# A change to a kernel

A Trainium2 kernel in raw Bass. Each change is traced through the code before it is run; then its result is given, and at the end why.

## The inputs

The reference program's inputs, by name, type and shape:

~~~text
L0_attn_x: float32 [8, 512, 128]
L0_attn_Wq: float32 [128, 128]
L0_attn_bq: float32 [128]
L0_attn_Wdown: float32 [128, 32]
L0_attn_bdown: float32 [32]
L0_attn_Wup: float32 [32, 256]
L0_attn_bup: float32 [256]
L0_attn_Wout: float32 [128, 128]
L0_attn_bout: float32 [128]
L0_ffn_ln1_weight: float32 [128]
L0_ffn_ln1_bias: float32 [128]
L0_ffn_ln2_weight: float32 [128]
L0_ffn_ln2_bias: float32 [128]
L0_ffn_qkv_weight: float32 [192, 128]
L0_ffn_proj_weight: float32 [128, 128]
L0_ffn_router_weight: float32 [128, 8]
L0_ffn_moe_w1: float32 [8, 128, 256]
L0_ffn_moe_w2: float32 [8, 256, 128]
~~~

## The kernel

This version passes the check below. Parts that the changes do not touch are left out, as marked.

~~~python
from contextlib import ExitStack
import numpy as np
import concourse.bass as bass
from concourse import mybir
F32 = mybir.dt.float32
BF16 = mybir.dt.bfloat16
U32 = mybir.dt.uint32
ALU = mybir.AluOpType
ACT = mybir.ActivationFunctionType
AX_X = mybir.AxisListType.X
P = 128
S, T, D = 8, 512, 128
TT = T // P
NT = S * TT
H, HD = 16, 8
LAT = 32
G, QH = 4, 4
GW = (QH + 2) * HD
QKV = G * GW
E, FF, TOPK = 8, 256, 2
FH = FF // P
CAP = int(np.ceil(S * T * TOPK / E * 1.25))
CT = CAP // P
SLOTS = E * CAP
EPS = 1e-5
SCALE = float(1.0 / np.sqrt(np.float32(HD)))
NEG = -3.0e38
CHUNK = S // 2
HELPED_QK = range(2, 7)
HELPED_PV = range(2, 6)
SUMMED_QK, QK_TILES = (0, 1, 2, 7), 2
BUSY, FEW_TILES = range(2, 6), 2
BANKS = 4
def build(nc, x, wq, bq, wdown, bdown, wupk, wupv, wout, bout, ln1w, ln1b, ln2w, ln2b,
          wqkv, wproj, wrouter, w1, w2, cos, sin, identf, ones1, tri, allones, rev8, ebase, dump, out):
    slots_d = nc.dram_tensor("slot_rows", (SLOTS + S * T * TOPK, D), F32, kind="Internal").ap()
    expert_d = nc.dram_tensor("expert_rows", (SLOTS, D), F32, kind="Internal").ap()
    with ExitStack() as ctx:
        def sb(name, shape, dt=F32):
            return ctx.enter_context(nc.sbuf_tensor(name, shape, dt))
        def ps(name, shape, dt=F32):
            return ctx.enter_context(nc.psum_tensor(name, shape, dt))
        def sem(name):
            return ctx.enter_context(nc.semaphore(name))
        def room(of, at, *shape):
            n = int(np.prod(shape))
            names = [f"a{k}" for k in range(len(shape))]
            return of[:, at:at + n].rearrange(f"p ({' '.join(names)}) -> p {' '.join(names)}", **dict(zip(names, shape)))
# ... lines 49 to 55 left out
        C = {n: sb("c_" + n, sizes[n], BF16 if n in ("tri", "allones") else F32) for n in given}
        xn_all = sb("xn_all", [P, S, TT, D])
        qkv_all = sb("qkv_all", [P, S, TT * QKV])
# ... lines 59 to 63 left out
        prod = sb("prod", [P, 6 * H * H * HD])
        prodA, prodB, prodC = (room(prod, i * 2 * H * H * HD, 2, H * H * HD) for i in range(3))
        score = sb("score", [P, 2, TT * H * H])
# ... lines 67 to 89 left out
        w1_sb = room(flat, 7 * CAP, 2, FF)
        w2_sb = room(flat, 7 * CAP + 2 * FF, 2, FH, D)
        value_buf = [prodB[:, 0, :], prodB[:, 1, :], prodC[:, 0, :], prodC[:, 1, :]]
        help_buf = qkv_all[:].rearrange("p s c -> p (s c)")[:, 0:H * H * HD]
        yg = room(flat, 0, S, TT, TOPK, D)
        gb = room(flat, 9216, 2, TT, D)
        xr = prodA.rearrange("p l (s a d) -> p (l s) a d", a=TT, d=D)
        aoT = sb("aoT", [P, T])
        UNIT = S * (S + 1) // 2 * QH * HD
        def from_key(kind, par, t):
            first = (t * S - t * (t - 1) // 2) * QH * HD
            return room(prod, (2 * kind + par) * 2 * UNIT, 2, UNIT)[:, :, first:first + (S - t) * QH * HD]
# ... lines 102 to 117 left out
        bank = [ps(f"bank{i}", [P, T]) for i in range(8)]
# ... lines 119 to 128 left out
        W = {n: sem(n) for n in names}
# ... lines 130 to 132 left out
        def ev(half, par):
            return 2 * half + par
        def after(half, par):
            return (half, 1) if par == 0 else (half + 1, 0)
        def wait_past(eng, name, count):
            if not isinstance(count, int) or count > 0:
                eng.wait_ge(W[name] if isinstance(name, str) else name, count)
# ... lines 140 to 152 left out
        def in_pairs(eng, body, last=S):
            body(0, 0, False)
            body(0, 1, False)
            with eng.Fori(1, last // 2) as half:
                for par in range(2):
                    body(half, par, True)
        n_consts = 16 * len(given)
        chunks = [(i, min(T, CAP - i)) for i in range(0, CAP, T)]
        PARTS = 3 + 3 * FH + 3
        def fourth(eng, first, expert, attention):
            def with_experts(half, par):
                first(half + 2, par)
                expert(half, 0)
                expert(half, 1)
                attention(half + 2, par)
            for s in (0, 1):
                first(s, s)
                attention(s, s)
            with_experts(0, 0)
            with eng.Fori(0, E // 4 - 1) as j:
                with_experts(2 * j + 1, 1)
                with_experts(2 * j + 2, 0)
            with_experts(E // 2 - 1, 1)
            for s in (S - 2, S - 1):
                first(s, s % 2)
                attention(s, s % 2)
        def few(s):
            return TT if isinstance(s, int) and s not in BUSY else FEW_TILES
        def help_before(s, helped):
            return min(max(s - helped.start, 0), len(helped)) if isinstance(s, int) else s - helped.start
        def value_products(eng, half, par, lg):
            at = (2 * par + lg) * GW + (QH + 1) * HD
            for t in range(S):
                i = eng.tensor_tensor(from_key(1, par, t)[:, lg].rearrange("p (s q d) -> p s q d", q=QH, d=HD), sc2[:, lg, t, t:S, :].unsqueeze(3).broadcast_to([P, S - t, QH, HD]),
                                      qkv_t[:, t, half, at:at + HD].unsqueeze(1).unsqueeze(1).broadcast_to([P, S - t, QH, HD]), ALU.mult)
            return i
        def qk_product(eng, dst, s, sp, a):
            at = slice(a * D, (a + 1) * D)
            return eng.tensor_tensor(dst.rearrange("p (h g d) -> p h g d", h=H, g=H),
                                     q_all[:, s, at].rearrange("p (h d) -> p h d", d=HD).unsqueeze(2).broadcast_to([P, H, H, HD]),
                                     k_all[:, s, at].rearrange("p (g d) -> p g d", d=HD).unsqueeze(1).broadcast_to([P, H, H, HD]), ALU.mult)
        def qk_product_wide(eng, dst, s, sp, a):
            at = slice(a * D, (a + 1) * D)
            return eng.tensor_tensor(dst.rearrange("p (d h g) -> p d h g", h=H, g=H),
                                     q_all[:, s, at].rearrange("p (h d) -> p d h", d=HD).unsqueeze(3).broadcast_to([P, HD, H, H]),
                                     k_all[:, s, at].rearrange("p (g d) -> p d g", d=HD).unsqueeze(2).broadcast_to([P, HD, H, H]), ALU.mult)
        def pv_product(eng, s, sp, a):
            return eng.tensor_tensor(value_buf[a].rearrange("p (g h d) -> p g h d", g=H, h=H),
                                     score[:, sp, a * H * H:(a + 1) * H * H].rearrange("p (h g) -> p g h", g=H).unsqueeze(3)
                                     .broadcast_to([P, H, H, HD]),
                                     v_all[:, s, a * D:(a + 1) * D].rearrange("p (d g) -> p g d", g=H).unsqueeze(2)
                                     .broadcast_to([P, H, H, HD]), ALU.mult)
        @block.sync
        def _(sp):
            for s in range(S):
                sp.dma_start(xn_all[:, s], x[s].rearrange("(a p) d -> p a d", p=P)).then_inc(x_in[s // CHUNK], 16)
            for n, src in given.items():
                sp.dma_start(C[n][:], src).then_inc(W["consts_in"], 16)
            sp.wait_ge(W["zero_done"], 1)
            for k in range(CT):
                sp.dma_start(slots_d[k * E * P:(k + 1) * E * P, :].rearrange("(p a) d -> p a d", p=P),
                             zeros[:].broadcast_to([P, E, D])).then_inc(W["zero_out"], 16)
            def load(half, par):
                e = ev(half, par)
                sp.dma_start(w1_sb[:, par], w1[e]).then_inc(w_in[par], 16)
                sp.dma_start(w2_sb[:, par], w2[e].rearrange("(f p) d -> p f d", p=P)).then_inc(w_in[par], 16)
                sp.dma_start(xe[:, par], slots_d[bass.ds(e * CAP, CAP), :].rearrange("(a p) d -> p a d", p=P)).then_inc(xe_in[par], 16)
            def store(half, par):
                e = ev(half, par)
                sp.wait_ge(W["part_kept"], PARTS * (e + 1))
                sp.dma_start(expert_d[bass.ds(e * CAP, CAP), :].rearrange("(a p) d -> p a d", p=P), ye[:, par]).then_inc(ye_out[par], 16)
            sp.wait_ge(W["index_done"], 1)
            sp.wait_ge(W["z2_kept"], S)
            sp.wait_ge(W["scattered"], 16 * NT * TOPK)
            load(0, 0)
            load(0, 1)
# ... lines 229 to 232 left out
            store(E // 2 - 1, 0)
            store(E // 2 - 1, 1)
            sp.wait_ge(W["score_done"], S)
            sp.dma_start(xr, x.rearrange("s (a p) d -> p (s a) d", p=P).rearrange("p (s a) d -> p s a d", a=TT)).then_inc(W["tail_in"], 16)
            with sp.Fori(0, S // 2) as half:
                for par in range(2):
                    s = ev(half, par)
                    sp.wait_ge(W["res_done"], s + 1)
                    sp.dma_start(out[s].rearrange("(a p) d -> p a d", p=P), xr[:, s]).then_inc(y_out[par], 16)
            for par in range(2):
                sp.wait_ge(y_out[par], 16 * (S // 2))
        @block.vector
        def _(dve):
            V = nc.vector
# ... lines 247 to 251 left out
            def link(name, ins):
                ins.then_inc(W[name], 1)
                count[name] += 1
                dve.wait_ge(W[name], count[name])
            def statistics(first, last):
                with dve.Fori(first, last) as s:
                    for a in range(TT):
                        i = V.bn_stats(stat[:, s * TT + a, :], xn_all[:, s, a, :])
                    i.then_inc(W["moments"], 1)
                count["moments"] += last - first
                dve.wait_ge(W["moments"], count["moments"])
            def deviations(first, last, row, devs):
                J = slice(first * TT, last * TT)
# ... lines 265 to 270 left out
                link("moments", V.tensor_tensor(dif, dif, dif, ALU.mult))
                V.scalar_tensor_tensor(inv, dif, float(D // 4), sq, ALU.mult, ALU.add).then_inc(W["moments"], 1)
                count["moments"] += 1
                dve.wait_ge(W["dev_done"], devs)
# ... lines 275 to 324 left out
            def rotate_q(s, first):
                q = q_all[:, s, :]
                dve.wait_ge(W["q_done"], s + 1)
                if not first:
                    dve.wait_ge(W["rope_q"], s)
                V.tensor_tensor(t1[:, 0], q, C["cos"][:], ALU.mult)
                V.tensor_tensor(halves(t2[:, 0])[:, :, 0, :], halves(q)[:, :, 1, :], halves(C["sin"][:])[:, :, 0, :], ALU.mult)
                V.tensor_tensor(halves(t2[:, 0])[:, :, 1, :], halves(q)[:, :, 0, :], halves(C["sin"][:])[:, :, 1, :],
                                ALU.mult).then_inc(W["q_read"], 1)
                dve.wait_ge(W["q_read"], s + 1)
                V.tensor_tensor(q, t1[:, 0], t2[:, 0], ALU.add).then_inc(W["rope_q"], 1)
            in_pairs(dve, unit)
            rotate_q(S - 1, False)
            def rotated(half, par):
                s = ev(half, par)
                dve.wait_ge(W["rope_k"], s + 1)
                V.tensor_tensor(k_all[:, s, :], turned_k[par][0], turned_k[par][1], ALU.add).then_inc(W["roped_k"], 1)
            def residual(half, par, steady):
                s = ev(half, par)
                dve.wait_ge(W["proj_ready"], s + 1)
                V.tensor_tensor(xn_all[:, s], bank[2 + par][:].rearrange("p (a d) -> p a d", a=TT), xn_all[:, s], ALU.add).then_inc(W["h1_done"], 1)
                dve.wait_ge(W["h1_done"], s + 1)
                for a in range(TT):
                    i = V.bn_stats(stat[:, s * TT + a, :], xn_all[:, s, a, :])
                i.then_inc(W["moments"], 1)
                rotated(half, par)
# ... lines 351 to 359 left out
                    n = s * TT + a
                    i = V.tensor_scalar(zb[:, s % CHUNK, a, :], xn_all[:, s, a, :], mom[:, 0, n:n + 1], mom[:, 1, n:n + 1], ALU.subtract, ALU.mult)
                i.then_inc(W["z2_done"], 1)
            dve.wait_ge(W["logit_ready"], S)
            V.tensor_copy(logit[:].rearrange("p n e -> p (n e)"), bank[6][:, 0:NT * E]).then_inc(W["logit_kept"], 1)
            def step(ins):
                link("route", ins)
# ... lines 367 to 382 left out
            step(V.tensor_tensor(gate[:, 1, :], gate[:, 1, :], gate[:, 0, :], ALU.mult))
            V.tensor_tensor(mask16[:], onehot[:, 0], onehot[:, 1], ALU.add).then_inc(W["mask_done"], 1)
            dve.wait_ge(W["pos_ready"], 1)
            tot = bank[1][:, 0:NT * E].rearrange("p (n e) -> p n e", e=E)
# ... lines 387 to 421 left out
                        i = V.scalar_tensor_tensor(h1[:, a, :], yg[:, s, a, k, :], gate_s[:, par, k, a:a + 1], h1[:, a, :], ALU.mult, ALU.add)
                    i.then_inc(W["f_step"], 1)
                    dve.wait_ge(W["f_step"], TOPK * s + k + 1)
            def scores(s, sp, made, helped):
                own = TT - 1 if helped else TT
                summed = QK_TILES if isinstance(s, int) and s in SUMMED_QK else 0
                before = (TT - 1) * s - QK_TILES * len([i for i in SUMMED_QK if i < (s if isinstance(s, int) else BUSY.stop)])
                def total(a):
                    if a < own:
                        dve.wait_ge(W["prod_done"], made + a + 1)
                        src = prodA[:, a % 2, :]
                    else:
                        dve.wait_ge(W["help_qk"], help_before(s, HELPED_QK) + 1)
                        src = help_buf
                    return V.tensor_reduce(score[:, sp, a * H * H:(a + 1) * H * H], src.rearrange("p (m d) -> p m d", d=HD), AX_X, ALU.add)
                wait_past(dve, "sum_done", before)
                wait_past(dve, "score_done", s)
                for a in range(own):
                    if a >= 2 and a - 2 >= summed:
                        total(a - 2).then_inc(W["sum_done"], 1)
                        dve.wait_ge(W["sum_done"], before + a - 1 - summed)
                    elif a >= 2:
                        dve.wait_ge(W["score_sum"], QK_TILES * SUMMED_QK.index(s) + a - 1)
                    elif summed == 0 and isinstance(s, int) and s - 1 in SUMMED_QK:
                        dve.wait_ge(W["score_sum"], QK_TILES * (SUMMED_QK.index(s - 1) + 1))
                    (qk_product_wide if a < summed else qk_product)(V, prodA[:, a % 2, :], s, sp, a).then_inc(W["prod_done"], 1)
                for a in range(max(own - 2, summed), TT - 1):
                    total(a).then_inc(W["sum_done"], 1)
                total(TT - 1).then_inc(W["score_done"], 1)
            def made(s, helped):
                return TT * s - help_before(s, helped)
            rows = lambda v: v.rearrange("p (m g) -> p m g", g=H)
            def normalize(s, par):
                dve.wait_ge(W["value_sum"], s + 1)
                if few(s) < TT:
                    dve.wait_ge(W["value_part"], s - BUSY.start + 1)
                if not isinstance(s, int) or s >= 2:
                    dve.wait_ge(W["ao_ready"], s - 1)
# ... lines 460 to 466 left out
            def branch_out(s):
                dve.wait_ge(W["attn_ready"], s + 1)
                V.tensor_tensor(q_all[:, s, :].rearrange("p (a d) -> p a d", a=TT), bank[4][:].rearrange("p (a d) -> p a d", a=TT),
                                C["bout"][:].unsqueeze(1).broadcast_to([P, TT, D]), ALU.add).then_inc(W["attn_done"], 1)
            def batch(par, s, helped, made_qk, helped_qk, made_pv):
                later = lambda n: not isinstance(s, int) or s >= n
                dve.wait_ge(W["score_done"], s + 1)
                n = QK_TILES if isinstance(s, int) and s in SUMMED_QK else 0
                if n:
                    dve.wait_ge(W["score_sum"], QK_TILES * (SUMMED_QK.index(s) + 1))
                parts = [(rows(bank[5][:, 0:n * H * H]), 0, n)] * (n > 0) + [(rows(score[:, par, n * H * H:]), n, TT)]
                for src, a, b in parts:
                    i = V.tensor_reduce(hmax[:, par, a * H:b * H], src, AX_X, ALU.max)
                i.then_inc(W["row_max"], 1)
                dve.wait_ge(W["row_max"], s + 1)
                for src, a, b in parts:
                    i = V.tensor_tensor(rows(score[:, par, a * H * H:b * H * H]), src,
                                        hmax[:, par, a * H:b * H].unsqueeze(2).broadcast_to([P, (b - a) * H, H]), ALU.subtract)
                i.then_inc(W["row_diff"], 1)
                if made_qk is not None:
                    if later(1):
                        dve.wait_ge(W["value_prod"], made_pv)
                    if later(HELPED_PV.start + 1):
                        dve.wait_ge(W["help_pv"], help_before(s, HELPED_PV))
                    scores(s + 1, 1 - par, made_qk, helped_qk)
                if later(2):
                    branch_out(s - 2)
                if later(1):
                    normalize(s - 1, 1 - par)
                dve.wait_ge(W["row_exp"], s + 1)
                if later(2):
                    dve.wait_ge(W["ao_done"], s - 1)
                V.tensor_reduce(hsum[:, par, :], rows(score[:, par]), AX_X, ALU.add).then_inc(W["row_sum"], 1)
                dve.wait_ge(W["row_sum"], s + 1)
                V.reciprocal(hsum[:, par, :], hsum[:, par, :]).then_inc(W["row_inv"], 1)
                if later(1):
                    dve.wait_ge(W["value_sum"], s)
                if later(BUSY.start + 1):
                    dve.wait_ge(W["value_part"], (s if not isinstance(s, int) else min(s, BUSY.stop)) - BUSY.start)
                if few(s) < TT:
                    dve.wait_ge(W["ao_ready"], s - 1)
                own = TT - 1 if helped else TT
                for a in range(own):
                    pv_product(V, s, par, a).then_inc(W["value_prod"], 1)
                for a in range(few(s), TT):
                    if a < own:
                        dve.wait_ge(W["value_prod"], made(s, HELPED_PV) + a + 1)
                    else:
                        dve.wait_ge(W["help_pv"], help_before(s, HELPED_PV) + 1)
                    i = V.tensor_reduce(ao[:, par, a, :], value_buf[a].rearrange("p (g m) -> p m g", g=H), AX_X, ALU.add)
                if few(s) < TT:
                    i.then_inc(W["value_part"], 1)
                dve.wait_ge(W["row_inv"], s + 1)
            dve.wait_ge(W["roped_k"], S)
            dve.wait_ge(W["rope_q"], S)
            dve.wait_ge(W["v_done"], S)
            scores(0, 0, 0, False)
            def fixed(s):
                batch(s % 2, s, s in HELPED_PV, made(s + 1, HELPED_QK) if s + 1 < S else None, s + 1 in HELPED_QK, made(s, HELPED_PV))
            fixed(0)
            fixed(1)
            fixed(2)
            with dve.Fori(1, S // 2 - 2) as half:
                for par in (1, 0):
                    s = 2 * half + 2 - par
                    batch(par, s, True, made(s + 1, HELPED_QK), True, made(s, HELPED_PV))
            fixed(S - 3)
            fixed(S - 2)
            in_pairs(dve, combine, S // 2)
            fixed(S - 1)
            def gated(half, par):
                s = ev(half, par)
                dve.wait_ge(W["silu_done"], s + 1)
                dve.wait_ge(W["attn_done"], s + 1)
                V.tensor_tensor(gb[:, par].rearrange("p a d -> p (a d)"), gb[:, par].rearrange("p a d -> p (a d)"), q_all[:, s, :], ALU.mult).then_inc(W["gate_done"], 1)
                dve.wait_ge(W["gate_done"], s + 1)
                dve.wait_ge(W["tail_in"], 16)
                V.tensor_tensor(xr[:, s], xr[:, s], gb[:, par], ALU.add).then_inc(W["res_done"], 1)
            branch_out(S - 2)
            normalize(S - 1, 1)
# ... lines 547 to 557 left out
        def _(pe):
            M = nc.tensor
            pe.wait_ge(W["consts_in"], n_consts)
            pe.wait_ge(W["filled"], 1)
            def transposes(dst, src):
                for a in range(TT):
                    i = M.transpose(dst[:, a * P:(a + 1) * P], src[:, a, :], C["identf"][:])
                return i
            def projected(dst, src, weight, width=D, stop=True):
                for a in range(TT):
                    i = M.matmul(dst[:, a * width:(a + 1) * width], src[:, a * P:(a + 1) * P], weight[:], start=True, stop=stop)
                return i
            def turn(s):
                pe.wait_ge(W["zb_done"], s + 1)
                if s >= 2:
                    pe.wait_ge(W["lnT_done"], s - 1)
                transposes(bank[s % 2], zb[:, s % CHUNK]).then_inc(W["zT_ready"], 1)
            def block_qkv(s):
                pe.wait_ge(W["lnT_done"], s + 1)
                if s >= 2:
                    pe.wait_ge(W["bqkv_done"], s - 1)
                for a in range(TT):
                    i = M.matmul(bank[2 + 2 * (s % 2) + a // 2][:, (a % 2) * QKV:(a % 2 + 1) * QKV], lnT[:, s % 2, a * P:(a + 1) * P],
                                 C["wqkv"][:], start=True, stop=True)
                i.then_inc(W["bqkv_ready"], 1)
# ... lines 583 to 587 left out
            def turn_branch(half, par, steady):
                s = ev(half, par)
                pe.wait_ge(W["xnb_done"], s + 1)
                if steady or par:
                    pe.wait_ge(W["xnT_done"], s)
                transposes(bank[0], xnb[:, par]).then_inc(W["xnT_ready"], 1)
# ... lines 594 to 614 left out
            def value_sums(half, par):
                u = ev(half, par)
                pe.wait_ge(W["pv_own"], u + 1)
                pe.wait_ge(W["pv_prod"], u + 1)
                wait_past(pe, "block_kept", u)
                total = bank[1][:].rearrange("p (l s w) -> p l s w", l=2, s=S)
                for t in range(S):
                    i = M.matmul(total[:, :, t:S, :], C["identf"][:], from_key(1, par, t).rearrange("p l (s w) -> p l s w", w=QH * HD),
                                 start=(t == 0), stop=(t == S - 1))
                i.then_inc(W["pv_ready"], 1)
            def second_stage(half, par, steady):
                turn_branch(half, par, steady)
                if steady or par:
                    value_sums(half if par else half - 1, 1 - par)
                project_branch(half, par, steady)
# ... lines 630 to 632 left out
            def turn_block(half, par, steady):
                s = ev(half, par)
                pe.wait_ge(W["aoc_done"], s + 1)
                if steady:
                    pe.wait_ge(W["bT_done"], s - 1)
                transposes(bank[par], aoc[:, par]).then_inc(W["bT_ready"], 1)
            def project_block(half, par, steady):
                s = ev(half, par)
                pe.wait_ge(W["bT_done"], s + 1)
                if steady:
                    pe.wait_ge(W["h1_done"], s - 1)
                projected(bank[2 + par], bT, C["wproj"]).then_inc(W["proj_ready"], 1)
# ... lines 645 to 647 left out
            pe.wait_ge(W["q_done"], S)
            pe.wait_ge(W["v_done"], S)
            pe.wait_ge(W["k_done"], S)
            def turn_normed(s):
                pe.wait_ge(W["z2_done"], s + 1)
                if s >= 2:
                    pe.wait_ge(W["x2T_done"], s - 1)
                transposes(bank[4 + s % 2], zb[:, s % CHUNK]).then_inc(W["z2T_ready"], 1)
            turn_normed(0)
            for s in range(S):
                if s + 1 < S:
                    turn_normed(s + 1)
                pe.wait_ge(W["x2T_done"], s + 1)
                projected(bank[6][:, s * TT * E:(s + 1) * TT * E], lnT[:, s % 2, :], C["wrouter"], E).then_inc(W["logit_ready"], 1)
            pe.wait_ge(W["mask_done"], 1)
            mask = mask16[:].rearrange("p n e -> p (n e)")
            M.matmul(bank[0][:, 0:NT * E], C["tri"][:], mask, start=True, stop=True)
            M.matmul(bank[1][:, 0:NT * E], C["allones"][:], mask, start=True, stop=True).then_inc(W["pos_ready"], 1)
            pe.wait_ge(W["index_done"], 1)
            def expert(half, par):
                e = ev(half, par)
                def free(k):
                    if not isinstance(e, int) or PARTS * e + k >= BANKS:
                        pe.wait_ge(W["part_kept"], PARTS * e + k - BANKS + 1)
                    return bank[k % BANKS]
# ... lines 673 to 679 left out
                for f in range(FH):
                    for m, (at, n) in enumerate(chunks):
                        dst = free(3 + 3 * f + m)
                        pe.wait_ge(W["part_kept"], PARTS * e + m + 1)
                        M.matmul(dst[:, 0:n], w1_sb[:, par, f * P:(f + 1) * P], xeT[:, at:at + n],
                                 start=True, stop=True).then_inc(W["part_ready"], 1)
                for q in range(3):
                    dst = free(3 + 3 * FH + q)
# ... lines 688 to 693 left out
            def turn_out(s, par):
                pe.wait_ge(W["ao_done"], s + 1)
                wait_past(pe, "attn_done", s)
                transposes(bank[4], ao[:, par]).then_inc(W["ao_ready"], 1)
            def project_out(s):
                pe.wait_ge(W["aoT_done"], s + 1)
                projected(bank[4], aoT, C["wout"]).then_inc(W["attn_ready"], 1)
            def sum_values(s, tiles):
                wait_past(pe, "ao_done", s)
                for a in tiles:
                    alone = isinstance(s, int) and s not in HELPED_PV
                    if a == TT - 1 and not alone:
                        pe.wait_ge(W["help_pv"], help_before(s, HELPED_PV) + 1)
                    else:
                        pe.wait_ge(W["value_prod"], TT * s - help_before(s, HELPED_PV) + a + 1)
                    for g in range(H):
                        i = M.matmul(bank[7][:, a * D:(a + 1) * D], C["identf"][:], value_buf[a][:, g * D:(g + 1) * D],
                                     start=(g == 0), stop=(g == H - 1))
                return i
            def sum_scores(s):
                if s > 0:
                    pe.wait_ge(W["row_diff"], s)
                for a in range(QK_TILES):
                    pe.wait_ge(W["prod_done"], TT * s - help_before(s, HELPED_QK) + a + 1)
                    for d in range(HD):
                        i = M.matmul(bank[5][:, a * H * H:(a + 1) * H * H], C["identf"][:], prodA[:, a % 2, d * H * H:(d + 1) * H * H],
                                     start=(d == 0), stop=(d == HD - 1))
                    i.then_inc(W["score_sum"], 1)
            def attention(s, par):
                later = not isinstance(s, int) or s >= 1
                if isinstance(s, int) and s + 1 in SUMMED_QK:
                    sum_scores(s + 1)
                if later:
                    turn_out(s - 1, 1 - par)
                tiles = range(few(s))
                last = sum_values(s, tiles[:2])
                if later:
                    project_out(s - 1)
                if few(s) > 2:
                    last = sum_values(s, tiles[2:])
                last.then_inc(W["value_sum"], 1)
            sum_scores(0)
            fourth(pe, lambda s, par: None, expert, attention)
            turn_out(S - 1, 1)
            project_out(S - 1)
        @block.scalar
        def _(act):
            A = nc.scalar
            def deviation(first, last, row, links):
                act.wait_ge(W["moments"], links)
                v = mom[:, row + 1, first * TT:last * TT]
                A.activation(v, v, ACT.Sqrt, bias=eps[:], scale=1.0 / D).then_inc(W["dev_done"], 1)
            act.wait_ge(W["filled"], 1)
            def root(c, row):
                deviation(c * CHUNK, (c + 1) * CHUNK, row, (2 * c + row // 2) * (CHUNK + 4) + CHUNK + 3)
            def keep_block_qkv(s):
                if s >= 2:
                    act.wait_ge(W["bqkv_ready"], s - 1)
                act.wait_ge(W["zT_ready"], s + 1)
                A.activation(lnT[:, s % 2, :], bank[s % 2][:], ACT.Identity, bias=C["ln1b"][:], scale=C["ln1w"][:]).then_inc(W["lnT_done"], 1)
                if s:
                    keep_qkv(s - 1)
            def keep_qkv(s):
                act.wait_ge(W["bqkv_ready"], s + 1)
                for k in range(2):
                    i = A.copy(qkv_t[:, s, 2 * k:2 * k + 2, :], bank[2 + 2 * (s % 2) + k][:, 0:2 * QKV].rearrange("p (a c) -> p a c", a=2))
                i.then_inc(W["bqkv_done"], 1)
# ... lines 761 to 794 left out
            def keep_sums(half, par):
                u = ev(half, par)
                at = 2 * par * GW
                act.wait_ge(W["pv_ready"], u + 1)
                A.copy(qkv_t[:, :, half, at:at + 2 * GW].rearrange("p s (l w) -> p l s w", l=2)[:, :, :, 0:QH * HD],
                       bank[1][:].rearrange("p (l s w) -> p l s w", l=2, s=S)).then_inc(W["block_kept"], 1)
# ... lines 801 to 804 left out
            def copy_block(half, par, steady):
                s = ev(half, par)
                if steady:
                    act.wait_ge(W["bT_ready"], s - 1)
                A.copy(aoc[:, par].rearrange("p a (g w) -> p a g w", g=G),
                       qkv_t[:, s].rearrange("p a (g w) -> p a g w", g=G)[:, :, :, 0:QH * HD]).then_inc(W["aoc_done"], 1)
            def keep_block(half, par, steady):
                s = ev(half, par)
                act.wait_ge(W["bT_ready"], s + 1)
                wait_past(act, "proj_ready", s)
                A.copy(bT, bank[par][:]).then_inc(W["bT_done"], 1)
# ... lines 816 to 846 left out
            def keep_attention(s):
                act.wait_ge(W["ao_ready"], s + 1)
                wait_past(act, "attn_ready", s)
                A.copy(aoT[:], bank[4][:]).then_inc(W["aoT_done"], 1)
            def exponentials(s, par):
                act.wait_ge(W["row_diff"], s + 1)
                A.activation(score[:, par, :], score[:, par, :], ACT.Exp, scale=SCALE).then_inc(W["row_exp"], 1)
            def attention(s, par):
                if not isinstance(s, int) or s >= 1:
                    keep_attention(s - 1)
            fourth(act, exponentials, expert, attention)
            keep_attention(S - 1)
            def silu(half, par, steady):
                s = ev(half, par)
                act.wait_ge(W["f_step"], TOPK * (s + 1))
                if steady:
                    act.wait_ge(W["res_done"], s - 1)
                A.activation(gb[:, par], xn_all[:, s], ACT.Silu).then_inc(W["silu_done"], 1)
            in_pairs(act, silu)
        @block.gpsimd
        def _(pool):
            Q = nc.gpsimd
            halves = lambda v: v.rearrange("p (m two f) -> p m two f", two=2, f=HD // 2)
            pool.wait_ge(W["consts_in"], n_consts)
            def key_products(half, par, steady):
                u = ev(half, par)
                if steady:
                    pool.wait_ge(W["qk_score"], u - 1)
                for lg in range(2):
                    at = (2 * par + lg) * GW
                    for t in range(S):
                        i = Q.tensor_tensor(from_key(0, par, t)[:, lg].rearrange("p (s q d) -> p s q d", q=QH, d=HD),
                                            qkv_t[:, t:S, half, at:at + QH * HD].rearrange("p s (q d) -> p s q d", d=HD),
                                            qkv_t[:, t, half, at + QH * HD:at + (QH + 1) * HD].unsqueeze(1).unsqueeze(1)
                                            .broadcast_to([P, S - t, QH, HD]), ALU.mult)
                i.then_inc(W["qk_prod"], 1)
            def own_values(half, par, steady):
                u = ev(half, par)
                if steady:
                    pool.wait_ge(W["pv_ready"], u - 1)
                pool.wait_ge(W["s_prob"], u + 1)
                value_products(Q, half, par, 1).then_inc(W["pv_prod"], 1)
            pool.wait_ge(W["bqkv_done"], S)
            pool.wait_ge(W["filled"], 1)
            staggered(pool, key_products, own_values)
            def rotate(half, par, steady):
                s = ev(half, par)
                k, (with_cos, with_sin) = k_all[:, s, :], turned_k[par]
                if steady:
                    pool.wait_ge(W["roped_k"], s - 1)
                pool.wait_ge(W["k_done"], s + 1)
                Q.tensor_tensor(with_cos, k, C["cos"][:], ALU.mult)
                Q.tensor_tensor(halves(with_sin)[:, :, 0, :], halves(k)[:, :, 1, :], halves(C["sin"][:])[:, :, 0, :], ALU.mult)
                Q.tensor_tensor(halves(with_sin)[:, :, 1, :], halves(k)[:, :, 0, :], halves(C["sin"][:])[:, :, 1, :],
                                ALU.mult).then_inc(W["rope_k"], 1)
            in_pairs(pool, rotate)
            def help_scores(s, par):
                pool.wait_ge(W["score_done"], s)
                qk_product(Q, help_buf, s, par, TT - 1).then_inc(W["help_qk"], 1)
            def help_values(s, par):
                pool.wait_ge(W["value_sum"], s)
                if not isinstance(s, int) or s > BUSY.start:
                    pool.wait_ge(W["value_part"], s - BUSY.start)
                pool.wait_ge(W["row_exp"], s + 1)
                pv_product(Q, s, par, TT - 1).then_inc(W["help_pv"], 1)
            pool.wait_ge(W["pv_ready"], S)
            pool.wait_ge(W["roped_k"], S)
            pool.wait_ge(W["rope_q"], S)
            pool.wait_ge(W["v_done"], S)
            pool.wait_ge(W["zero_out"], 16 * CT)
            pool.wait_ge(W["index_done"], 1)
            pool.wait_ge(W["z2_kept"], S)
            for k in range(TOPK):
                for n in range(NT):
                    Q.indirect_dma_start(slots_d, bass.IndirectOffsetOnAxis(ap=scatter_at[:, k, n:n + 1], axis=0),
                                         z2_all[:, n // TT, n % TT, :], None).then_inc(W["scattered"], 16)
            pool.wait_ge(W["scattered"], 16 * NT * TOPK)
            help_scores(2, 0)
            help_scores(3, 1)
            help_values(2, 0)
            with pool.Fori(1, S // 2 - 2) as half:
# ... lines 928 to 933 left out
            for par in range(2):
                pool.wait_ge(ye_out[par], 16 * (E // 2))
            for s in range(S):
                if s >= 2:
                    pool.wait_ge(gathered[s % 2], 16 * TT * TOPK * (s // 2))
                for a in range(TT):
                    for k in range(TOPK):
# ... lines 941 to 943 left out
def kernel(L0_attn_x, L0_attn_Wq, L0_attn_bq, L0_attn_Wdown, L0_attn_bdown, L0_attn_Wup, L0_attn_bup, L0_attn_Wout,
# ... lines 945 to 951 left out
    own = np.ascontiguousarray
# ... lines 953 to 957 left out
    arrays = dict(
# ... lines 959 to 965 left out
        identf=np.eye(P, dtype=np.float32), ones1=np.ones((1, P), np.float32),
        tri=np.triu(np.ones((P, P), np.float32), 1).astype(bf16), allones=np.ones((P, P), bf16),
        rev8=np.tile(np.arange(E, 0, -1, dtype=np.float32), (P, 1)),
        ebase=np.tile(np.arange(E, dtype=np.float32) * CAP, (P, 1)),
# ... lines 970 to 972 left out
    aps = {n: nc.dram_tensor(f"in_{n}", a.shape, mybir.dt.from_np(a.dtype), kind="ExternalInput").ap() for n, a in arrays.items()}
    out = nc.dram_tensor("out", (S, T, D), F32, kind="ExternalOutput").ap()
# ... lines 975 to 978 left out
~~~

## The check

Each version is built for the chip and then run in the instruction-level simulator with its race detector on. The run must end, and the outputs must be finite and agree with the reference within bounds. A version can fail by a data race, a semaphore race, a deadlock, NaN or inf, wrong values, a read of memory that it has not written, or a refusal by the build. The simulator fills memory that was never written with NaN and refuses most reads of bytes that still belong to an earlier tile.

## Change 1, to the kernel above

~~~diff
--- before.py
+++ after.py
@@ -26,7 +26,8 @@
 SCALE = float(1.0 / np.sqrt(np.float32(HD)))
 NEG = -3.0e38
 CHUNK = S // 2
-HELPED_QK = range(2, 7)
+LOOP = range(3, 7)
+HELPED_QK = [2, 1, 0] + [2] * len(LOOP) + [0]
 HELPED_PV = range(2, 6)
 SUMMED_QK, QK_TILES = (0, 1, 2, 7), 2
 BUSY, FEW_TILES = range(2, 6), 2
@@ -90,7 +91,9 @@
         w1_sb = room(flat, 7 * CAP, 2, FF)
         w2_sb = room(flat, 7 * CAP + 2 * FF, 2, FH, D)
         value_buf = [prodB[:, 0, :], prodB[:, 1, :], prodC[:, 0, :], prodC[:, 1, :]]
-        help_buf = qkv_all[:].rearrange("p s c -> p (s c)")[:, 0:H * H * HD]
+        past = room(qkv_all[:].rearrange("p s c -> p (s c)"), 0, 2, H * H * HD)
+        help_buf = {0: {2: value_buf[0], 3: value_buf[1]}, 1: {3: value_buf[2]}}
+        help_buf.update({s: {2: past[:, 0], 3: past[:, 1]} for s in range(2, S)})
         yg = room(flat, 0, S, TT, TOPK, D)
         gb = room(flat, 9216, 2, TT, D)
         xr = prodA.rearrange("p l (s a d) -> p (l s) a d", a=TT, d=D)
@@ -178,6 +181,14 @@
                 attention(s, s % 2)
         def few(s):
             return TT if isinstance(s, int) and s not in BUSY else FEW_TILES
+        def counted(s, of_batch):
+            if isinstance(s, int):
+                return sum(of_batch(i) for i in range(s))
+            each = of_batch(LOOP.start)
+            return each * s + (counted(LOOP.start, of_batch) - each * LOOP.start)
+        helped_qk = lambda i: HELPED_QK[i]
+        own_qk = lambda i: TT - HELPED_QK[i]
+        vector_sums = lambda i: TT - 1 - (QK_TILES if i in SUMMED_QK else 0)
         def help_before(s, helped):
             return min(max(s - helped.start, 0), len(helped)) if isinstance(s, int) else s - helped.start
         def value_products(eng, half, par, lg):
@@ -233,6 +244,7 @@
             store(E // 2 - 1, 0)
             store(E // 2 - 1, 1)
             sp.wait_ge(W["score_done"], S)
+            sp.wait_ge(W["score_sum"], QK_TILES * len(SUMMED_QK))
             sp.dma_start(xr, x.rearrange("s (a p) d -> p (s a) d", p=P).rearrange("p (s a) d -> p s a d", a=TT)).then_inc(W["tail_in"], 16)
             with sp.Fori(0, S // 2) as half:
                 for par in range(2):
@@ -360,6 +372,50 @@
                     n = s * TT + a
                     i = V.tensor_scalar(zb[:, s % CHUNK, a, :], xn_all[:, s, a, :], mom[:, 0, n:n + 1], mom[:, 1, n:n + 1], ALU.subtract, ALU.mult)
                 i.then_inc(W["z2_done"], 1)
+            def scores(s, sp):
+                kind = s if isinstance(s, int) else LOOP.start
+                summed = QK_TILES if kind in SUMMED_QK else 0
+                own = TT - HELPED_QK[kind]
+                order = [a for a in ((0, 2, 1, 3) if summed else (0, 1, 2, 3)) if a < own]
+                buf = {0: 0, 1: 1, 2: 1, 3: 0}
+                assert summed or own <= 2
+                sums = counted(s, vector_sums)
+                def product(a):
+                    (qk_product_wide if a < summed else qk_product)(V, prodA[:, buf[a], :], s, sp, a).then_inc(W["prod_done"], 1)
+                def total(a):
+                    nonlocal sums
+                    if a < own:
+                        dve.wait_ge(W["prod_done"], counted(s, own_qk) + order.index(a) + 1)
+                        src = prodA[:, buf[a], :]
+                    else:
+                        dve.wait_ge(W["help_qk"], counted(s, helped_qk) + a - own + 1)
+                        src = help_buf[kind][a]
+                    i = V.tensor_reduce(score[:, sp, a * H * H:(a + 1) * H * H], src.rearrange("p (m d) -> p m d", d=HD), AX_X, ALU.add)
+                    i.then_inc(W["score_done" if a == TT - 1 else "sum_done"], 1)
+                    sums = sums + 1
+                if kind > 0:
+                    dve.wait_ge(W["sum_done"], sums)
+                    dve.wait_ge(W["score_done"], s)
+                    if kind - 1 in SUMMED_QK:
+                        dve.wait_ge(W["score_sum"], QK_TILES * len([i for i in SUMMED_QK if i < kind]))
+                product(0)
+                if summed and own > 2:
+                    product(2)
+                    total(2)
+                    dve.wait_ge(W["sum_done"], sums)
+                    product(1)
+                    if own > 3:
+                        dve.wait_ge(W["score_sum"], QK_TILES * SUMMED_QK.index(kind) + 1)
+                        product(3)
+                    total(3)
+                else:
+                    product(1)
+                    for a in range(summed, TT):
+                        total(a)
+            dve.wait_ge(W["roped_k"], S)
+            dve.wait_ge(W["rope_q"], S)
+            dve.wait_ge(W["v_done"], S)
+            scores(0, 0)
             dve.wait_ge(W["logit_ready"], S)
             V.tensor_copy(logit[:].rearrange("p n e -> p (n e)"), bank[6][:, 0:NT * E]).then_inc(W["logit_kept"], 1)
             def step(ins):
@@ -422,32 +478,6 @@
                         i = V.scalar_tensor_tensor(h1[:, a, :], yg[:, s, a, k, :], gate_s[:, par, k, a:a + 1], h1[:, a, :], ALU.mult, ALU.add)
                     i.then_inc(W["f_step"], 1)
                     dve.wait_ge(W["f_step"], TOPK * s + k + 1)
-            def scores(s, sp, made, helped):
-                own = TT - 1 if helped else TT
-                summed = QK_TILES if isinstance(s, int) and s in SUMMED_QK else 0
-                before = (TT - 1) * s - QK_TILES * len([i for i in SUMMED_QK if i < (s if isinstance(s, int) else BUSY.stop)])
-                def total(a):
-                    if a < own:
-                        dve.wait_ge(W["prod_done"], made + a + 1)
-                        src = prodA[:, a % 2, :]
-                    else:
-                        dve.wait_ge(W["help_qk"], help_before(s, HELPED_QK) + 1)
-                        src = help_buf
-                    return V.tensor_reduce(score[:, sp, a * H * H:(a + 1) * H * H], src.rearrange("p (m d) -> p m d", d=HD), AX_X, ALU.add)
-                wait_past(dve, "sum_done", before)
-                wait_past(dve, "score_done", s)
-                for a in range(own):
-                    if a >= 2 and a - 2 >= summed:
-                        total(a - 2).then_inc(W["sum_done"], 1)
-                        dve.wait_ge(W["sum_done"], before + a - 1 - summed)
-                    elif a >= 2:
-                        dve.wait_ge(W["score_sum"], QK_TILES * SUMMED_QK.index(s) + a - 1)
-                    elif summed == 0 and isinstance(s, int) and s - 1 in SUMMED_QK:
-                        dve.wait_ge(W["score_sum"], QK_TILES * (SUMMED_QK.index(s - 1) + 1))
-                    (qk_product_wide if a < summed else qk_product)(V, prodA[:, a % 2, :], s, sp, a).then_inc(W["prod_done"], 1)
-                for a in range(max(own - 2, summed), TT - 1):
-                    total(a).then_inc(W["sum_done"], 1)
-                total(TT - 1).then_inc(W["score_done"], 1)
             def made(s, helped):
                 return TT * s - help_before(s, helped)
             rows = lambda v: v.rearrange("p (m g) -> p m g", g=H)
@@ -468,7 +498,7 @@
                 dve.wait_ge(W["attn_ready"], s + 1)
                 V.tensor_tensor(q_all[:, s, :].rearrange("p (a d) -> p a d", a=TT), bank[4][:].rearrange("p (a d) -> p a d", a=TT),
                                 C["bout"][:].unsqueeze(1).broadcast_to([P, TT, D]), ALU.add).then_inc(W["attn_done"], 1)
-            def batch(par, s, helped, made_qk, helped_qk, made_pv):
+            def batch(par, s, helped, made_pv):
                 later = lambda n: not isinstance(s, int) or s >= n
                 dve.wait_ge(W["score_done"], s + 1)
                 n = QK_TILES if isinstance(s, int) and s in SUMMED_QK else 0
@@ -483,12 +513,12 @@
                     i = V.tensor_tensor(rows(score[:, par, a * H * H:b * H * H]), src,
                                         hmax[:, par, a * H:b * H].unsqueeze(2).broadcast_to([P, (b - a) * H, H]), ALU.subtract)
                 i.then_inc(W["row_diff"], 1)
-                if made_qk is not None:
+                if not isinstance(s, int) or s + 1 < S:
                     if later(1):
                         dve.wait_ge(W["value_prod"], made_pv)
                     if later(HELPED_PV.start + 1):
                         dve.wait_ge(W["help_pv"], help_before(s, HELPED_PV))
-                    scores(s + 1, 1 - par, made_qk, helped_qk)
+                    scores(s + 1, 1 - par)
                 if later(2):
                     branch_out(s - 2)
                 if later(1):
@@ -501,6 +531,8 @@
                 V.reciprocal(hsum[:, par, :], hsum[:, par, :]).then_inc(W["row_inv"], 1)
                 if later(1):
                     dve.wait_ge(W["value_sum"], s)
+                else:
+                    dve.wait_ge(W["score_done"], 2)
                 if later(BUSY.start + 1):
                     dve.wait_ge(W["value_part"], (s if not isinstance(s, int) else min(s, BUSY.stop)) - BUSY.start)
                 if few(s) < TT:
@@ -517,19 +549,15 @@
                 if few(s) < TT:
                     i.then_inc(W["value_part"], 1)
                 dve.wait_ge(W["row_inv"], s + 1)
-            dve.wait_ge(W["roped_k"], S)
-            dve.wait_ge(W["rope_q"], S)
-            dve.wait_ge(W["v_done"], S)
-            scores(0, 0, 0, False)
             def fixed(s):
-                batch(s % 2, s, s in HELPED_PV, made(s + 1, HELPED_QK) if s + 1 < S else None, s + 1 in HELPED_QK, made(s, HELPED_PV))
+                batch(s % 2, s, s in HELPED_PV, made(s, HELPED_PV))
             fixed(0)
             fixed(1)
             fixed(2)
             with dve.Fori(1, S // 2 - 2) as half:
                 for par in (1, 0):
                     s = 2 * half + 2 - par
-                    batch(par, s, True, made(s + 1, HELPED_QK), True, made(s, HELPED_PV))
+                    batch(par, s, True, made(s, HELPED_PV))
             fixed(S - 3)
             fixed(S - 2)
             in_pairs(dve, combine, S // 2)
@@ -659,6 +687,17 @@
                     turn_normed(s + 1)
                 pe.wait_ge(W["x2T_done"], s + 1)
                 projected(bank[6][:, s * TT * E:(s + 1) * TT * E], lnT[:, s % 2, :], C["wrouter"], E).then_inc(W["logit_ready"], 1)
+            def sum_scores(s):
+                if s > 0:
+                    pe.wait_ge(W["row_diff"], s)
+                for a in range(QK_TILES):
+                    pe.wait_ge(W["prod_done"], counted(s, own_qk) + 1 + (0 if a == 0 else 1 if own_qk(s) == 2 else 2))
+                    for d in range(HD):
+                        i = M.matmul(bank[5][:, a * H * H:(a + 1) * H * H], C["identf"][:], prodA[:, a, d * H * H:(d + 1) * H * H],
+                                     start=(d == 0), stop=(d == HD - 1))
+                    i.then_inc(W["score_sum"], 1)
+            pe.wait_ge(W["x2T_done"], S)
+            sum_scores(0)
             pe.wait_ge(W["mask_done"], 1)
             mask = mask16[:].rearrange("p n e -> p (n e)")
             M.matmul(bank[0][:, 0:NT * E], C["tri"][:], mask, start=True, stop=True)
@@ -710,15 +749,6 @@
                         i = M.matmul(bank[7][:, a * D:(a + 1) * D], C["identf"][:], value_buf[a][:, g * D:(g + 1) * D],
                                      start=(g == 0), stop=(g == H - 1))
                 return i
-            def sum_scores(s):
-                if s > 0:
-                    pe.wait_ge(W["row_diff"], s)
-                for a in range(QK_TILES):
-                    pe.wait_ge(W["prod_done"], TT * s - help_before(s, HELPED_QK) + a + 1)
-                    for d in range(HD):
-                        i = M.matmul(bank[5][:, a * H * H:(a + 1) * H * H], C["identf"][:], prodA[:, a % 2, d * H * H:(d + 1) * H * H],
-                                     start=(d == 0), stop=(d == HD - 1))
-                    i.then_inc(W["score_sum"], 1)
             def attention(s, par):
                 later = not isinstance(s, int) or s >= 1
                 if isinstance(s, int) and s + 1 in SUMMED_QK:
@@ -732,7 +762,6 @@
                 if few(s) > 2:
                     last = sum_values(s, tiles[2:])
                 last.then_inc(W["value_sum"], 1)
-            sum_scores(0)
             fourth(pe, lambda s, par: None, expert, attention)
             turn_out(S - 1, 1)
             project_out(S - 1)
@@ -901,8 +930,11 @@
                                 ALU.mult).then_inc(W["rope_k"], 1)
             in_pairs(pool, rotate)
             def help_scores(s, par):
-                pool.wait_ge(W["score_done"], s)
-                qk_product(Q, help_buf, s, par, TT - 1).then_inc(W["help_qk"], 1)
+                kind = s if isinstance(s, int) else LOOP.start
+                if kind > 1:
+                    pool.wait_ge(W["score_done"], s)
+                for a in range(TT - HELPED_QK[kind], TT):
+                    qk_product(Q, help_buf[kind][a], s, par, a).then_inc(W["help_qk"], 1)
             def help_values(s, par):
                 pool.wait_ge(W["value_sum"], s)
                 if not isinstance(s, int) or s > BUSY.start:
@@ -910,6 +942,11 @@
                 pool.wait_ge(W["row_exp"], s + 1)
                 pv_product(Q, s, par, TT - 1).then_inc(W["help_pv"], 1)
             pool.wait_ge(W["pv_ready"], S)
+            pool.wait_ge(W["qk_score"], S)
+            for s in range(2):
+                pool.wait_ge(W["roped_k"], s + 1)
+                pool.wait_ge(W["rope_q"], s + 1)
+                help_scores(s, s)
             pool.wait_ge(W["roped_k"], S)
             pool.wait_ge(W["rope_q"], S)
             pool.wait_ge(W["v_done"], S)
@@ -921,7 +958,6 @@
                     Q.indirect_dma_start(slots_d, bass.IndirectOffsetOnAxis(ap=scatter_at[:, k, n:n + 1], axis=0),
                                          z2_all[:, n // TT, n % TT, :], None).then_inc(W["scattered"], 16)
             pool.wait_ge(W["scattered"], 16 * NT * TOPK)
-            help_scores(2, 0)
             help_scores(3, 1)
             help_values(2, 0)
             with pool.Fori(1, S // 2 - 2) as half:
~~~

### Trace

1. Hunks in order.
- Constants: HELPED_QK becomes [2,1,0,2,2,2,2,0]; LOOP is range(3,7).
- Buffers: `past` is two 2048-column rooms in qkv_all. help_buf is value_buf[0] and [1] for s=0, value_buf[2] for s=1, `past` for s>=2.
- Counters: counted, own_qk, helped_qk, vector_sums.
- sync: a wait on score_sum >= 8 before loading xr.
- vector: a new scores; scores(0,0) moves ahead of routing; batch loses three arguments and gains `wait_ge(W["score_done"], 2)` for s=0.
- tensor: sum_scores(0) moves ahead of mask_done; bank 5.
- gpsimd: help_scores takes several tiles, s=0,1 go before the scatter, help_scores(2,0) goes.

2. Does counted agree with real increments? own_qk is 2,3,4,2,2,2,2,4, so the prod_done bases are 0,2,5,9,11,13,15,17. In the loop, 2*s+(9-6) gives 11 at s=4 and 13 at s=5. helped_qk bases are 0,2,3,3,5,7,9; the loop form 2*s-3 gives 5 and 7. vector_sums is 1,1,1,3,3,3,3,1, bases 0,1,2,3,6,9,12,15; the loop form 3*s-6 gives 6 and 9. All agree.

3. scores(0): own=2, order [0,1]. product(0) and product(1) bring prod_done to 2. total(2) waits help_qk 1 and reads value_buf[0]; total(3) waits help_qk 2 and reads value_buf[1]. sum_done is 1, score_done 1. sum_scores(0) waits prod_done 1 and 2. These match.

4. scores(1), in batch(0): waits sum_done 1, score_done 1, score_sum 2. product(0) is 3 in half 0, product(2) is 4 in half 1; total(2) waits 2+1+1=4 and makes sum_done 2, which is awaited before product(1) overwrites half 1 (prod_done 5). total(3) waits help_qk 3 and reads value_buf[2]. sum_scores(1) waits 3 and 2+1+2=5, reading halves 0 and 1, which hold tiles 0 and 1 then. Half 0 is not rewritten, as own is 3.

5. scores(2), in batch(1): waits sum_done 2, score_done 2, score_sum 4. Products 0,2,1 are 6,7,8. product(3) overwrites half 0; may PE still read it? `wait_ge(W["score_sum"], QK_TILES * SUMMED_QK.index(kind) + 1)` is 5, the increment after tile 0. total(3) waits 5+3+1=9. sum_scores(2) waits 6 and 8. Half 1 is next written in scores(3), behind score_sum 6.

6. scores(3) to scores(6): own=2, totals 0 and 1 from prodA, 2 and 3 from `past`. For s=3 help_qk waits are 4 and 5. A symbolic s would take kind 3, whose score_sum wait of 6 also holds for s=4,5. The Fori has half=1 only, calling scores(4) and scores(5), each helped by 2, so kind 3 would be right for them too.

7. scores(7): products 18,19,20, then score_sum 7, then product(3) at 21. sum_scores(7) waits 18 and 17+1+2=20. It needs row_diff 7, from batch(6), issued before scores(7). The sync wait of 8 is 2*4 and protects half 1 before xr lands on prodA.

8. Can PE and Vector wait on each other? Vector in batch(1) needs score_sum 5; PE reaches sum_scores(2) after attention(0), whose value_prod comes from batch(0). turn_out(0) in attention(1) follows sum_scores(2) and needs ao_done from normalize(0), after scores(2). No circle. The same order at batch(6) and attention(6) works, since attention(5) needs nothing from scores(7).

9. The earlier position: PE waits prod_done for sum_scores(0) after sending all logits, while Vector makes the products before waiting logit_ready. Vector waits help_qk 1 and 2; gpsimd gives them after pv_ready 8, qk_score 8, roped_k and rope_q 1, all from phases already past. No wait leads back to routing.

10. Is bank 5 free for sum_scores(0)? It held z2T for odd s; `pe.wait_ge(W["x2T_done"], S)` covers the reader. Experts use banks 0 to 3, the mask products 0 and 1, the logits 6. Later writes wait row_diff s, after the last earlier batch that read the bank: batch(s-1) for s=1 and 2, batch(2) for s=7.

11. Do the early gpsimd writes clash in prod? UNIT is 1152, so the key areas take columns 0 to 9216: kind 0 up to 4608, kind 1 after. value_buf[0] to [2] are 4096 to 10240. Kind 0 is read up to qk_score, kind 1 by PE up to pv_ready; both are awaited at 8. Columns 9216 to 10240 could hold t1, t2 or turned_k, whose places are in left-out lines; gpsimd waits only for rope 1 or 2 here. This stays unseen.

12. Vector's early prodA is 0 to 4096, kind 0 only. The gpsimd writers there are behind rope_k, which Vector has followed through roped_k 8. Whether zb or a routing temporary shares prod or score is also in left-out lines.

13. The value buffers after help: pv_product of batch(0) overwrites value_buf[0..3]. Readers are total(2) and total(3) of scores(0) and total(3) of scores(1). The new else branch, score_done 2, follows the last of them, the first two being earlier on the Vector queue, which the Trainium skill's PSUM page calls strict FIFO.

14. `past` reuse: help_scores(s) waits score_done s, so total(3) of s-1 has completed. total(2) carries only sum_done; is it finished? It is earlier on the same strict FIFO queue, and scores(s) itself starts with `wait_ge(W["sum_done"], sums)`. The gpsimd wait does not include that, so the queue order closes it. For s=3 there is no earlier `past` reader. The width doubles to 4096 of 6144 columns; the block reads of qkv_t are long over.

15. Score buffer: scores(s+1) writes parity 1-par behind value_prod and, from s=3, help_pv, unchanged. q_all: branch_out(s-2) in batch(s) follows total(3) of s-2, which awaited the helper's reads.

16. Removed help_scores(2,0): HELPED_QK[2] is 0 and scores(2) reads no help. help_scores(3,1) supplies 4 and 5. The gpsimd loop body and the lines right after it are left out; together they must give 4, 5 and 6. No printed line still uses HELPED_QK.start.

17. Operands: gpsimd touches SBUF only, the multiply layouts are those of qk_product, and each helped tile is at least 2, so never the wide layout that PE sums. `nonlocal sums` binds the scores local.

18. Weighing: every printed count and reuse closes. The riskiest new access is the early gpsimd write to value_buf[0..2], closed for the key areas by pv_ready 8 and qk_score 8, and afterwards by score_done 2. The remainder of risk is aliasing in unseen lines, which would be a race. A pass is forecast.

Verdict before the run: it passes the check (chance of passing: 75 in 100).

### Result

The version passed the check.

## Why change 1 passed

A near version failed with a data race:

~~~text
RaceCondition: Single-core race (core 0)
WRITE(prod) without proper synchronization with prior op READ(prod) which is PE instruction #1068, but this WRITE is only synchronized with PE instructions through #1066. The current op is SDMA packets on HWDGE queue of SP (qSPDynamicHW) engines 0,1,2,3,4,5,6,7,8,9,10,11,12,13,14,15 (#74 on engine 0).
Prior Instruction I-3160 :  PE Matmult out=[dt.float32@bank5_set+256:[[512, 128], [1, 256]]] in=[dt.float32@prod_set+2304:[[12288, 128], [1, 256]], dt.float32@c_identf_set:[[128, 128], [1, 128]]] start_tensor_calc=False stop_tensor_calc=False tile_size=(128, 128) tile_position=(0, 0) 
[cut]
~~~

From that version to this one:

~~~diff
--- before.py
+++ after.py
@@ -245,4 +245,5 @@
             store(E // 2 - 1, 1)
             sp.wait_ge(W["score_done"], S)
+            sp.wait_ge(W["score_sum"], QK_TILES * len(SUMMED_QK))
             sp.dma_start(xr, x.rearrange("s (a p) d -> p (s a) d", p=P).rearrange("p (s a) d -> p s a d", a=TT)).then_inc(W["tail_in"], 16)
             with sp.Fori(0, S // 2) as half:
~~~

`scores` now gives tiles 0 to 3 the halves `buf = {0: 0, 1: 1, 2: 1, 3: 0}`. In `scores(7)`, tile 2 uses half 1 before tile 1, and tile 3 goes into half 0. So Vector waits only for `score_sum` 2*3+1 = 7, the end of PE's tile 0, and `score_done` 8 says nothing about PE's reads of tile 1 in half 1. The `xr` load covers all of `prodA`, columns 0 to 4096, so it needs `sp.wait_ge(W["score_sum"], QK_TILES * len(SUMMED_QK))`, which is 8.

In the kernel before the change, tiles 2 and 3 overwrote both halves after waits for 7 and 8, so `score_done` implied that both sums were complete.

The near version differs by that wait alone. Its message names an SP queue write to `prod` against PE #1068, synchronized only through #1066. The read starts at 2304 = 2048 + 256, and the output is `bank5` + 256: tile 1, d = 1, of `sum_scores`. #1066 is likely the last matmul of tile 0. The message does not print s; s = 7 follows from the code. The rule, that a DMA write must be ordered after an engine's read, comes from the message; the missing order comes from the code.

On a chip. No chip run of this version is shown, and a pass in the simulator leaves that open.

The trace in hindsight. The forecast was right. Step 7 decided it: it counts `score_sum` 7 before product(3) and says the sync wait of 8 "protects half 1 before xr lands on prodA", which is the pair the near version's message shows. Recounted, the bases 0,2,5,9,11,13,15,17 and 0,1,2,3,6,9,12,15, UNIT 1152, the 9216 columns and the 6144 columns of `qkv_all` hold. Step 1 has one false count: `batch` loses two arguments, `made_qk` and `helped_qk`, and not three; nothing later rests on it. Step 18 ranked the early gpsimd writes as riskiest. Steps 11 and 12 left aliasing with unseen buffers open, and step 16 rested on the left-out gpsimd loop body and the lines right after it; the pass settles these for the simulator only.

To carry over. When a change reorders which tiles reuse a double buffer, recheck every later writer of it: a completion count that used to imply another engine had finished reading both halves may now cover only one.
